# A change to a kernel

A Trainium2 kernel in raw Bass. Each change is traced through the code before it is run; then its result is given, and at the end why.

## The inputs

The reference program's inputs, by name, type and shape:

~~~text
L0_attn_x: float32 [8, 512, 128]
L0_attn_Wg: float32 [128, 128]
L0_attn_bg: float32 [128]
L0_attn_Wi: float32 [128, 128]
L0_attn_bi: float32 [128]
L0_attn_A: float32 [128]
L0_attn_Bp: float32 [128]
L0_attn_Cp: float32 [128]
L0_attn_Dp: float32 [128]
L0_attn_gamma: float32 [128]
L0_attn_beta: float32 [128]
L0_attn_Wfg: float32 [128, 128]
L0_attn_bfg: float32 [128]
L0_attn_Wfu: float32 [128, 128]
L0_attn_bfu: float32 [128]
L0_attn_Wfd: float32 [128, 128]
L0_attn_bfd: float32 [128]
L0_attn_Wo: float32 [128, 128]
L0_attn_bo: float32 [128]
L0_ffn_Wg: float32 [128, 12]
L0_ffn_Wup: float32 [12, 128, 512]
L0_ffn_bup: float32 [12, 512]
L0_ffn_Wdown: float32 [12, 512, 128]
L0_ffn_bdown: float32 [12, 128]
~~~

## The kernel

This version passes the check below. Parts that the changes do not touch are left out, as marked.

~~~python
from contextlib import ExitStack
import concourse.bass as bass
from concourse import mybir
F32 = mybir.dt.float32
BF16 = mybir.dt.bfloat16
U32 = mybir.dt.uint32
I32 = mybir.dt.int32
ALU = mybir.AluOpType
ACT = mybir.ActivationFunctionType
AX = mybir.AxisListType
P = 128
D = 128
HID = 512
C = HID // P
E = 12
EX = E + 1
K = 3
T = 4096
NH = 2
NT = T // P // NH
NQ = NT // 4
NTL = (K * NT * P + E * (P - 1)) // P
NG = (NTL + 3) // 4
CAP = NT * P + P
# ... lines 25 to 31 stand in the diff
RSQRT_SEED = float(0x5F3759DF)
COUNTS = "worked out on the chip from counts of at most a half's tokens"
NPH = 4
TILES = [(n, n % 2, k) for n in range(NPH) for k in range(NTL)]
# ... lines 36 to 78 stand in the diff
        return NG * n + k // 4 + 1
    if k == NTL - 1 and n + 1 < NPH:
        return NG * (n + 1)
    return None
def ring():
    used, last, n = {}, {}, 0
# ... lines 85 to 95 left out
        for step in SLOTS["P"][i]:
# ... lines 97 to 101 left out
class Tick:
    def __init__(self, sem):
        self.sem, self.n = sem, 0
    def on(self, i):
        i.then_inc(self.sem, 1)
        self.n += 1
        return self.n
def macaron_kernel(nc, a, out):
    with ExitStack() as ctx:
        def sb(name, shape, dt=F32):
            return ctx.enter_context(nc.sbuf_tensor(name, shape, dt))
        def sem(name):
            return ctx.enter_context(nc.semaphore(name))
        psum = [ctx.enter_context(nc.psum_tensor(f"ps{i}", [P, 512], F32)) for i in range(8)]
        HB, YB = psum[0:2], psum[2:4]
        xs = [nc.dram_tensor(f"xs{h}", [ROWS, DX[h]], F32, kind="Internal").ap() for h in range(NH)]
        ys = [nc.dram_tensor(f"ys{h}", [NTL * P, D], F32, kind="Internal").ap() for h in range(NH)]
        yk = nc.dram_tensor("yk", [K * NT * P, D], F32, kind="Internal").ap()
        WU = [sb(f"WU{i}", [P, HID]) for i in range(NW)]
        WD = sb("WD", [P, E, HID])
        BU = sb("BU", [P, E * C])
        BD = sb("BD", [P, E * D])
        X = sb("X", [P, NH * NT, D])
        XN = [sb(f"XN{h}", [P, NT, DX[h]]) for h in range(NH)]
# ... lines 126 to 133 left out
        ioei, ioe = sb("ioei", [P, EX], I32), sb("ioe", [P, EX])
        capi, cap = sb("capi", [P, EX], I32), sb("cap", [P, EX])
        ioci, ioc = sb("ioci", [P, NT], I32), sb("ioc", [P, NT])
        iotli, iotl = sb("iotli", [P, NTL], I32), sb("iotl", [P, NTL])
        toki = sb("toki", [P, NT], I32)
        gl = sb("gl", [P, 1])
        one = sb("one", [P, EX])
        pad = sb("pad", [P, DX[1]])
# ... lines 142 to 146 left out
        st6 = [sb(f"st6{c}", [P, 4, 6]) for c in range(NQ)]
        mv = [sb(f"mv{c}", [P, 4, 2]) for c in range(NQ)]
        v1, nr, na, nb = ([sb(f"{n}{c}", [P, 4]) for c in range(NQ)] for n in ("v1", "nr", "na", "nb"))
        IX = [sb(f"IX{c}", [P, 4, 8], U32) for c in range(NQ)]
        WHO = [sb(f"WHO{c}", [P, 4, K]) for c in range(NQ)]
        OH4 = sb("OH4", [P, NQ, K, 4, E], BF16)
        OH = [OH4[:, c] for c in range(NQ)]
        M = [sb(f"M{c}", [P, 4, E], BF16) for c in range(NQ)]
        SLF4, SLD4 = sb("SLF4", [P, NQ, K, 4]), sb("SLD4", [P, NQ, K, 4])
        tk4 = sb("tk4", [P, NQ, K, 4, E])
        SY = [sb(f"SY{h}", [P, NQ, K, 4], U32) for h in range(NH)]
        M01, SL2, tk = sb("M01", [P, 4, E]), sb("SL2", [P, 4, E]), sb("tk", [P, K, 4, E])
        V = [sb(f"V{h}", [P, NT, 8]) for h in range(NH)]
        dV, eV = sb("dV", [P, NT, K]), sb("eV", [P, NT, K])
        sV, rV = sb("sV", [P, NT]), sb("rV", [P, NT])
        WK = [sb(f"WK{h}", [P, NT, K]) for h in range(NH)]
# ... lines 163 to 169 stand in the diff
        eP = [sb(f"eP{n}", [1, E], U32) for n in range(NPH)]
        xl = [sb(f"xl{i}", [P, 4, DX[1]]) for i in range(NXL)]
        xT = [sb(f"xT{i}", [P, 512]) for i in range(2)]
        hT = [sb(f"hT{i}", [P, HID]) for i in range(3)]
        Ys = [sb(f"Ys{i}", [P, 4, D]) for i in range(NYS)]
        eq, dk = sb("eq", [P, 4, 2]), sb("dk", [P, 4])
        row = [sb(f"row{i}", [P, 4], U32) for i in range(NROW)]
        YG = sb("YG", [P, NT, K, D])
        s_x = [sem(f"s_x{i}") for i in range(NH * NQ)]
        s_wg, s_v, s_bur, s_bor, s_b3, s_wdn, s_bd = (sem(n) for n in (
            "s_wg", "s_v", "s_bur", "s_bor", "s_b3", "s_wdn", "s_bd"))
# ... lines 181 to 188 stand in the diff
        s_xl = [sem(f"s_xl{i}") for i in range(NXL)]
# ... lines 190 to 198 stand in the diff
        s_fy = [sem(f"s_fy{q}") for q in range(NQ)]
        xv = a["x"].rearrange("b s d -> (b s) d").rearrange("(t p) d -> p t d", p=P)
        ov = out.rearrange("b s d -> (b s) d").rearrange("(t p) d -> p t d", p=P)
        wup = a["ffn_Wup"].rearrange("e p n -> (e p) n")
# ... lines 203 to 215 left out
        def table(e, t, g, top):
            return nc.values_load_multi_w_load_instructions(
                t[0:1, 4 * g:4 * g + size(g)], engines=(e.engine,), min_val=0, max_val=top,
                skip_runtime_bounds_check_because=COUNTS)[1]
# ... lines 220 to 226 stand in the diff
            e.dma_start(wgate[:], a["ffn_Wg"]).then_inc(s_wg, 16)
            for q in range(1, NQ):
                load_x(q)
            e.dma_start(bur[:], a["ffn_bup"].rearrange("e (c d) -> (e c) d", d=P)).then_inc(s_bur, 16)
# ... lines 231 to 243 left out
            for h in range(NH):
                e.dma_start(xs[h][E * CAP:ROWS, :], pad[:, 0:DX[h]]).then_inc(s_pad[h], 16)
# ... lines 246 to 248 left out
            def load_w(i):
                n, h, k = TILES[i]
                if k % 4 == 0:
                    e.wait_ge(s_tab, n + 1)
                    for j, v in enumerate(table(e, eD[n], k // 4, D * (E - 1))):
                        w_at[j] = v
                if i >= NW:
                    e.wait_ge(s_up, i - NW + 1)
                e.dma_start(WU[i % NW][:], wup[bass.ds(w_at[k % 4], P), :]).then_inc(s_w[i % NW], 16)
            def load_rows(m):
                n, g = m // NG, m % NG
                h = n % 2
                e.wait_ge(s_tab, n + 1)
                at = table(e, eR[n], g, ROWS - P)
                e.wait_ge(s_sc[h], 16 * K * NT * (n // 2 + 1))
                e.wait_ge(s_pad[h], 16 * (1 + E * (n // 2 + 1)))
                if m >= NXL:
                    e.wait_ge(s_xp, m - NXL + 1)
                if m >= 3 * NG + NXL:
# ... lines 268 to 319 stand in the diff
                e.wait_ge(s_cb[q], 3)
                for k in range(K):
                    src = yk.rearrange("(k t p) d -> k p t d", k=K, p=P)[k]
                    e.dma_start(YG[:, 4 * q:4 * q + 4, k, :], src[:, 4 * q:4 * q + 4, :]).then_inc(s_fy[q], 16)
            e.wait_ge(s_fin, 4)
# ... lines 325 to 327 left out
            e.wait_ge(s_fin, 5)
# ... lines 329 to 331 left out
            e.wait_ge(s_fin, 6)
            store(7)
            e.wait_ge(s_out, 16 * NH * NQ)
        @block.gpsimd
        def _(e):
# ... lines 337 to 345 left out
            e.iota(toki[:], [[P, NT]], base=0, channel_multiplier=1).then_inc(s_iota, 1)
# ... lines 347 to 352 left out
            def scatter_x(h, q, p):
                r = 4 * (2 * p + h) + q
                e.wait_ge(s_xn, r + 1)
                e.wait_ge(s_sx, r + 1)
                if p:
                    e.wait_ge(s_xp, NG * (h + 1))
                for j in range(4):
                    for k in range(K):
                        e.indirect_dma_start(
# ... lines 362 to 379 stand in the diff
                e.wait_ge(s_Y, i + 1)
                e.wait_ge(s_row, g + 1)
                e.indirect_dma_start(
                    yk, bass.IndirectOffsetOnAxis(row[g % NROW][:, k % 4:k % 4 + 1], 0),
                    Ys[(3 * NG + g) % NYS][:, k % 4, :], None,
                    bounds_check=K * NT * P - 1, oob_is_err=False).then_inc(s_yk[(3 * NG + g) % NYS], 16)
            for i in range(-1, 3 * NTL):
                for kind, h, q, p in SLOTS["G"][i]:
                    if kind == "K":
# ... lines 389 to 398 stand in the diff
            wd_at = {}
            def bank(step, u=0):
                b, before = USED[step][u]
                if before:
# ... lines 403 to 408 left out
            def side(step):
                kind, h, q, p = step
                r, c = 4 * (2 * p + h) + q + 1, 4 * h + q + 1
                xrq = [XN[h][:, 4 * q + j, 0:D] for j in range(4)]
                if kind == "T":
                    e.wait_ge(s_xn, r)
                    turn4(bank(step), xrq).then_inc(s_tp, 1)
                elif kind == "L":
                    e.wait_ge(s_te, r)
# ... lines 418 to 420 left out
                    i.then_inc(s_lg, 1)
                elif kind == "K":
                    e.wait_ge(s_m, r)
# ... lines 424 to 461 left out
            def turn_x(m):
                n, g = m // NG, m % NG
                ps = bank(("X", m, 0, 0))
                e.wait_ge(s_xl[m % NXL], landed(m))
                for j in range(size(g)):
                    i = e.transpose(ps[:, j * P:(j + 1) * P], xl[m % NXL][:, j, 0:D], ident[:])
                i.then_inc(s_xp, 1)
                e.wait_ge(s_tab, n + 1)
                for j, v in enumerate(table(e, eW[n], g, HID * (E - 1))):
                    wd_at[(m, j)] = v
            def up(i):
                n, h, k = TILES[i]
                m, j = NG * n + k // 4, k % 4
                e.wait_ge(s_w[i % NW], 16 * (i // NW + 1))
                e.wait_ge(s_xh, m + 1)
                if i >= 2:
                    e.wait_ge(s_h, i - 1)
                for c in range(C):
                    x = e.matmul(HB[i % 2][:, c * P:(c + 1) * P], WU[i % NW][:, c * P:(c + 1) * P],
                                 xT[m % 2][:, j * P:(j + 1) * P], start=True, stop=True)
                x.then_inc(s_up, 1)
            def down(i):
                n, h, k = TILES[i]
                r = wd_at.pop((NG * n + k // 4, k % 4))
                e.wait_ge(s_h, i + 1)
                if i >= 2:
                    e.wait_ge(s_Y, i - 1)
                for c in range(C):
                    x = e.matmul(YB[i % 2][:, 0:D], hT[i % 3][:, c * P:(c + 1) * P], WDf[:, bass.ds(r + c * P, P)],
                                 start=(c == 0), stop=(c == C - 1))
                x.then_inc(s_dn, 1)
            e.wait_ge(s_id, 1)
            e.wait_ge(s_bur, 16)
            e.transpose(bank(("B", 0, 0, 0))[:, 0:E * C], bur[:], ident[0:E * C, 0:E * C]).then_inc(s_but, 1)
            e.wait_ge(s_lt, 1)
            e.wait_ge(s_wg, 16)
            for step in SLOTS["P"][-1]:
                side(step)
            turn_x(0)
# ... lines 501 to 516 stand in the diff
                e.matmul(psum[4 + x][:], ident[:], X[:, 4 * g:4 * g + 4, :].rearrange("p t d -> p (t d)"),
                         start=True, stop=False)
                for k in range(K):
# ... lines 520 to 524 left out
        def _(e):
            b_at = {}
            def side(step):
                kind, h, q, p = step
                r, c = 4 * (2 * p + h) + q + 1, 4 * h + q + 1
                xrq = [XN[h][:, 4 * q + j, 0:D] for j in range(4)]
                ps = [psum[b] for b, _ in USED.get(step, [])]
                if kind == "T":
                    e.wait_ge(s_tp, r)
                    e.activation(sT[q][:], ps[0][:], ACT.Copy).then_inc(s_te, 1)
                elif kind == "G":
                    e.wait_ge(s_l1, c)
                    e.wait_ge(s_sc[h], 16 * K * NT)
                    for j in range(4):
# ... lines 539 to 544 stand in the diff
                elif kind in ("A2", "A5"):
                    e.wait_ge(*((s_g2, c) if kind == "A2" else (s_g5, c)))
                    half, whole = (bgh, vec["bg"]) if kind == "A2" else (bfgh, vec["bfg"])
                    e.wait_ge(s_ac, 1)
                    e.activation(tg[q][:], ps[0][:], ACT.Tanh, bias=half[:, 0:1], scale=0.5)
                    e.activation(ag[q][:], ps[0][:], ACT.Identity, bias=whole[:, 0:1]).then_inc(
                        s_a2 if kind == "A2" else s_a5, 1)
                elif kind == "A3":
                    e.wait_ge(s_l3, c)
                    for j in range(4):
                        i = e.activation(xrq[j], ps[0][:, j * P:(j + 1) * P], ACT.Identity, bias=na[q][:, j:j + 1],
                                         scale=nr[q][:, j:j + 1])
                    i.then_inc(s_n3, 1)
# ... lines 558 to 561 left out
                elif kind == "A6":
                    e.wait_ge(s_p6, c)
                    e.activation(sT[q][:], ps[0][:], ACT.Identity, bias=vec["bfd"][:, 0:1], scale=0.5).then_inc(s_e6, 1)
                elif kind == "Z":
                    n = 2 * p + h
                    e.wait_ge(s_dV, n + 1)
                    e.activation(eV[:], dV[:], ACT.Exp).then_inc(s_eV, 1)
                    e.activation(gl[:], gl[:], ACT.Gelu)
            def turn_x(m):
                n, g = m // NG, m % NG
                w = size(g) * P
                e.wait_ge(s_tab, n + 1)
                for j, v in enumerate(table(e, eB[n], g, C * (E - 1))):
                    b_at[(m, j)] = v
                e.wait_ge(s_xp, m + 1)
                if m >= 2:
                    n2, g2 = (m - 2) // NG, (m - 2) % NG
                    e.wait_ge(s_up, NTL * n2 + 4 * g2 + size(g2))
                e.activation(xT[m % 2][:, 0:w], psum[USED[("X", m, 0, 0)][0][0]][:, 0:w], ACT.Copy).then_inc(s_xh, 1)
            def gelu(i):
# ... lines 582 to 586 left out
                for c in range(C):
                    x = e.activation(hT[i % 3][:, c * P:(c + 1) * P], HB[i % 2][:, c * P:(c + 1) * P], ACT.Gelu,
                                     bias=BU[:, bass.ds(b + c, 1)])
                x.then_inc(s_h, 1)
            e.wait_ge(s_but, 1)
            e.activation(BU[:], psum[USED[("B", 0, 0, 0)][0][0]][:, 0:E * C], ACT.Copy).then_inc(s_bu, 1)
            for step in SLOTS["A"][-1]:
                side(step)
            turn_x(0)
# ... lines 596 to 601 stand in the diff
                    side(step)
            for x, q in enumerate((0, 2)):
                e.wait_ge(s_fy[q], 16 * K)
# ... lines 605 to 609 left out
            for x, q in enumerate((0, 2)):
                g = NQ + q
                e.wait_ge(s_fp, x + 1)
                e.activation(X[:, 4 * g:4 * g + 4, :].rearrange("p t d -> p (t d)"), psum[4 + x][:], ACT.Copy
                             ).then_inc(s_fe, 1)
        @block.vector
# ... lines 616 to 625 stand in the diff
                dv.on(i)
                e.wait_ge(s_dv, dv.n)
                dv.on(e.tensor_scalar(v1[q][:], mv[q][:, :, 1], eps, None, ALU.add))
                e.wait_ge(s_dv, dv.n)
                dv.on(e.tensor_scalar(nr[q][:].bitcast(I32), v1[q][:].bitcast(I32), -0.5, RSQRT_SEED, ALU.mult, ALU.add))
                e.wait_ge(s_dv, dv.n)
                dv.on(e.tensor_tensor(na[q][:], v1[q][:], nr[q][:], ALU.mult))
                for n in range(3):
                    e.wait_ge(s_dv, dv.n)
                    dv.on(e.scalar_tensor_tensor(nb[q][:], na[q][:], -0.5, nr[q][:], ALU.mult, ALU.mult))
                    e.wait_ge(s_dv, dv.n)
                    if n < 2:
# ... lines 638 to 659 stand in the diff
                g = 4 * h + q
                xq = [X[:, 4 * g + j, :] for j in range(4)]
                ps = [psum[b] for b, _ in USED.get(step, [])]
                who = XN[1][:, 4 * q:4 * q + 4, D:D + K] if h else WHO[q][:]
                if kind == "N":
                    if p == 0:
# ... lines 666 to 676 stand in the diff
                    e.wait_ge(s_lg, r)
                    if p:
                        e.wait_ge(s_sc[h], 16 * K * NT)
# ... lines 680 to 697 left out
                    e.tensor_tensor(M[q][:], M01[:], OH[q][:, 2, :, :], ALU.add).then_inc(s_m, 1)
                elif kind == "K":
                    ct = ps[0]
                    before = cap[:, 0:E] if q == 0 else RC[h][:, (q - 1) % 2, :]
                    e.wait_ge(s_ct, r)
                    if p:
                        e.wait_ge(s_sc[h], 16 * K * NT)
# ... lines 705 to 709 left out
                    dv.on(e.tensor_tensor(
                        tk[:, :, :, :].rearrange("p k t e -> p k (t e)"),
                        OH[q][:, :, :, :].rearrange("p k t e -> p k (t e)"),
                        SL2[:, :, :].rearrange("p t e -> p (t e)").rearrange("p (o n) -> p o n", o=1).to_broadcast(
                            [P, K, 4 * E]), ALU.mult))
                    e.wait_ge(s_dv, dv.n)
# ... lines 716 to 726 stand in the diff
                    e.wait_ge(s_a2, c)
                    e.scalar_tensor_tensor(ag[q][:], i2[:], vec["bi"][:, 0:1], ag[q][:], ALU.add, ALU.mult).then_inc(s_c1, 1)
                    e.wait_ge(s_c1, c)
                    dv.on(e.scalar_tensor_tensor(tg[q][:], tg[q][:], 1.0, ag[q][:], ALU.add, ALU.mult))
                elif kind == "C2":
                    e.wait_ge(s_dv, dv.n)
                    dv.on(e.tensor_tensor_scan(sT[q][:], vec["A"][:, 0:1].to_broadcast([P, 512]), tg[q][:], 0.0,
                                               ALU.mult, ALU.add))
                    dv.on(e.tensor_scalar(ag[q][:], tg[q][:], cD[:, 0:1], None, ALU.mult))
                    e.wait_ge(s_dv, dv.n)
                    e.scalar_tensor_tensor(sT[q][:], sT[q][:], cB[:, 0:1], ag[q][:], ALU.mult, ALU.add).then_inc(s_c2, 1)
# ... lines 738 to 745 stand in the diff
                    e.wait_ge(s_a5, c)
                    dv.on(e.scalar_tensor_tensor(ag[q][:], i5[:], vec["bfu"][:, 0:1], ag[q][:], ALU.add, ALU.mult))
                    e.wait_ge(s_dv, dv.n)
                    e.scalar_tensor_tensor(tg[q][:], tg[q][:], 1.0, ag[q][:], ALU.add, ALU.mult).then_inc(s_u5, 1)
                elif kind == "A7":
# ... lines 751 to 820 stand in the diff
                if n == 3:
                    e.wait_ge(s_xl[m % NXL], landed(m))
                    dv.on(e.tensor_tensor(
                        eq[:, 0:k, :], xl[m % NXL][:, 0:k, D + 1:D + K],
                        EF[n][:, 4 * g:4 * g + k].rearrange("p (j o) -> p j o", o=1).to_broadcast([P, k, 2]), ALU.is_equal))
                    e.wait_ge(s_dv, dv.n)
                    dv.on(e.scalar_tensor_tensor(dk[:, 0:k], eq[:, 0:k, 1], 2.0, eq[:, 0:k, 0], ALU.mult, ALU.add))
                    e.wait_ge(s_dv, dv.n)
                    if g >= NROW:
                        e.wait_ge(*stored(m - NROW))
                    e.scalar_tensor_tensor(row[g % NROW][:, 0:k], dk[:, 0:k], float(NT * P), xl[m % NXL][:, 0:k, DX[1] - 1],
                                           ALU.mult, ALU.add).then_inc(s_row, 1)
                for j, v in enumerate(table(e, eD[n], g, D * (E - 1))):
                    bd_at[(m, j)] = v
            def bias_down(i):
                n, h, k = TILES[i]
                e.wait_ge(s_dn, i + 1)
                m = NG * n + k // 4
                if k % 4 == 0 and m >= NYS:
                    e.wait_ge(*stored(m - NYS))
                e.tensor_tensor(Ys[m % NYS][:, k % 4, :], YB[i % 2][:, 0:D], BD[:, bass.ds(bd_at.pop((m, k % 4)), D)],
                                ALU.add).then_inc(s_Y, 1)
# ... lines 843 to 847 left out
            e.memset(pad[:, DX[1] - 1:DX[1]], OUTSIDE).then_inc(s_cst, 1)
# ... lines 849 to 855 left out
            for n in range(3):
                e.tensor_copy(bob[n][:], bor[n][:]).then_inc(s_bp, 1)
                e.wait_ge(s_bp, 2 * n + 1)
                if n < 2:
                    e.tensor_tensor(bor[n + 1][:], bor[n][:], bob[n][:], ALU.subtract).then_inc(s_bp, 1)
# ... lines 861 to 866 left out
            e.tensor_scalar(cD[:], vec["Dp"][:], 0.5, None, ALU.mult)
            dv.on(e.tensor_tensor(bc[:], vec["Bp"][:], vec["Cp"][:], ALU.mult))
            e.wait_ge(s_dv, dv.n)
# ... lines 870 to 879 stand in the diff
            for q in (1, 3):
                g = NQ + q
                e.wait_ge(s_fy[q], 16 * K)
                for k in range(K):
                    for j in range(4):
# ... lines 885 to 888 left out
                        if k == K - 1 and j == 3:
                            i.then_inc(s_fin, 1)
# ... lines 891 to 911 left out
~~~

## The check

Each version is built for the chip and then run in the instruction-level simulator with its race detector on. The run must end, and the outputs must be finite and agree with the reference within bounds. A version can fail by a data race, a semaphore race, a deadlock, NaN or inf, wrong values, a read of memory that it has not written, or a refusal by the build. The simulator fills memory that was never written with NaN and refuses most reads of bytes that still belong to an earlier tile.

## Change 1, to the kernel above

~~~diff
--- before.py
+++ after.py
@@ -25,7 +25,7 @@
 ROWS = E * CAP + P
 DX = (D, D + 4)
 OUTSIDE = 1.0e5
-NW = 4
+NW = 6
 NXL = 3
 NYS = 6
 NROW = 7
@@ -36,43 +36,57 @@
 NI = len(TILES)
 def size(g):
     return min(4, NTL - 4 * g)
-FIRST = [("V", "N", 0), ("PA", "T", 0), ("V", "N", 1), ("PV", "L", 0), ("PA", "T", 1), ("PVG", "K", 0), ("V", "N", 2),
-         ("PV", "L", 1), ("PA", "T", 2), ("PVG", "K", 1), ("V", "N", 3), ("PV", "L", 2), ("PA", "T", 3),
+FIRST = [("VA", "N", 0), ("PA", "T", 0), ("VA", "N", 1), ("PV", "L", 0), ("PA", "T", 1), ("PVG", "K", 0), ("VA", "N", 2),
+         ("PV", "L", 1), ("PA", "T", 2), ("PVG", "K", 1), ("VA", "N", 3), ("PV", "L", 2), ("PA", "T", 3),
          ("PVG", "K", 2), ("PV", "L", 3), ("PVG", "K", 3)]
-ROUTE = [("V", "N", 0), ("PA", "T", 1), ("PV", "L", 3), ("PVG", "K", 5)]
-CHAIN = [("G", "Y", 0), ("V", "G0", 0), ("V", "G1", 1), ("V", "G2", 2), ("V", "S1", 3), ("A", "G", 4), ("PA", "A1", 5),
-         ("PA", "A2", 6), ("V", "C1", 7), ("V", "C2", 8), ("P", "A3", 9), ("V", "S3", 9), ("A", "A3", 10),
-         ("PA", "A4", 11), ("PA", "A5", 12), ("V", "U5", 13), ("PA", "A6", 14), ("PV", "A7", 15), ("V", "N", 16),
-         ("PA", "T", 18), ("PV", "L", 19), ("PVG", "K", 21)]
-CHAIN_AT = (9, 16, 23, 30)
-TABLE_AT = (42, 53, 53)
-FINAL_AT = (14, 28, 42)
+ROUTE = [("V", "N", 0), ("V", "N'", 1), ("A", "N", 2), ("PA", "T", 3), ("PV", "L", 4), ("PVG", "K", 6)]
+ROUTE_AT = (2, 9, 16, 23)
+CHAIN = [("V", "G0", -4), ("V", "G1", -3), ("V", "G2", -1), ("V", "G3", 0), ("V", "S1", 1), ("A", "G", 2), ("PA", "A1", 3),
+         ("PA", "A2", 4), ("V", "C1", 5), ("V", "C2", 6), ("P", "A3", 7), ("V", "S3", 7), ("V", "S3'", 8), ("A", "A3", 9),
+         ("PA", "A4", 10), ("PA", "A5", 11), ("V", "U5", 12), ("PA", "A6", 13), ("PV", "A7", 14), ("V", "N", 15),
+         ("V", "N'", 16), ("A", "N", 17), ("PA", "T", 18), ("PV", "L", 19), ("PVG", "K", 20)]
+CHAIN_AT = (14, 20, 26, 32)
+TABLES = [("V", "Z0", 0), ("A", "Z", 1), ("V", "Z1", 1), ("V", "Z2", 2), ("V", "Z3", 3), ("V", "Z4", 4)]
+TABLES_AT = (30, 53, 53)
+FINAL_AT = tuple(10 + (17 * t) // 4 for t in range(NT))
 def schedule():
-    slots = {x: {i: [] for i in range(-1, NI + 3)} for x in "PAVGS"}
+    slots = {x: {i: [] for i in range(-1, NI)} for x in "PAVGS"}
     def put(engines, i, kind, h, q, p):
         for x in engines:
             slots[x][i].append((kind, h, q, p))
+    def tables(i, h, p):
+        for engines, kind, at in TABLES:
+            put(engines, i + at, kind, h, 0, p)
+        for x in range(E // 2):
+            put("S", i + 1 + x if i + x + 1 < NTL * (2 * p + h) else NTL * (2 * p + h) - 1, "P", h, x, p)
     for engines, kind, q in FIRST:
         put(engines, -1, kind, 0, q, 0)
-    put("VAS", -1, "Z", 0, 0, 0)
+        if kind == "N":
+            put("V", -1, "N'", 0, q, 0)
+    for engines, kind, _ in TABLES:
+        put(engines, -1, kind, 0, 0, 0)
+    for x in range(E // 2):
+        put("S", -1, "P", 0, x, 0)
     for q in range(NQ):
         for engines, kind, at in ROUTE:
-            put(engines, 4 + 9 * q + at, kind, 1, q, 0)
-    put("VAS", TABLE_AT[0], "Z", 1, 0, 0)
+            put(engines, ROUTE_AT[q] + at, kind, 1, q, 0)
+    tables(TABLES_AT[0], 1, 0)
     for n in (1, 2):
         h = n - 1
         for q in range(NQ):
-            put("G", NTL * n + 4, "Y", h, q, 0)
-            for engines, kind, at in CHAIN[1:]:
+            put("G", NTL * n, "Y", h, q, 0)
+        for q in range(NQ):
+            for engines, kind, at in CHAIN:
                 put(engines, NTL * n + CHAIN_AT[q] + at, kind, h, q, 1)
-        put("VAS", NTL * n + TABLE_AT[n], "Z", h, 0, 1)
-    for q in range(NQ):
-        at = NTL * 3 + FINAL_AT[q] if q < 3 else NI + 2
-        for k in range(K):
-            put("V", at, f"F{k}", 0, q, 1)
+        tables(NTL * n + TABLES_AT[n], h, 1)
+    for t in range(NT):
+        put("V", NTL * 3 + min(FINAL_AT[t], NTL - 1), f"F{t % 4}", 0, t // 4, 1)
     return slots
 SLOTS = schedule()
 RING = {"T": 1, "L": 1, "K": 1, "A1": 1, "A2": 2, "A3": 1, "A4": 1, "A5": 2, "A6": 1, "A7": 1}
+def downs(i):
+    k = TILES[i][2]
+    return [i - 2, i - 1, i] if k == NTL - 1 else [i - 2] if k >= 2 else []
 def next_group(i):
     n, _, k = TILES[i]
     if k % 4 == 0 and k // 4 + 1 < NG:
@@ -163,7 +177,7 @@
         SX = [sb(f"SX{h}", [P, K, NT], U32) for h in range(NH)]
         RC = [sb(f"RC{h}", [P, 2, E]) for h in range(NH)]
         cnt, nte, end, base, dlt = (sb(n, [P, EX]) for n in ("cnt", "nte", "end", "base", "dlt"))
-        gt, ge = sb("gt", [P, E, NT]), sb("ge", [P, NTL, EX])
+        gt, ge, stp = sb("gt", [P, E, NT]), sb("ge", [P, NTL, E]), sb("stp", [P, E])
         ei, RF, RR = sb("ei", [P, NTL]), sb("RF", [1, NTL]), sb("RR", [1, NTL])
         EF = [sb(f"EF{n}", [P, NTL]) for n in range(NPH)]
         eB, eD, eW, eR = ([sb(f"{x}{n}", [1, NTL], U32) for n in range(NPH)] for x in ("eB", "eD", "eW", "eR"))
@@ -181,8 +195,8 @@
         s_dv, s_pool = sem("s_dv"), sem("s_pool")
         s_iota, s_id, s_lt, s_cst, s_bp, s_ac, s_but, s_bu = (sem(n) for n in (
             "s_iota", "s_id", "s_lt", "s_cst", "s_bp", "s_ac", "s_but", "s_bu"))
-        s_xn, s_tp, s_te, s_lg, s_m, s_ct, s_sx, s_tab, s_dV, s_eV, s_sy = (sem(n) for n in (
-            "s_xn", "s_tp", "s_te", "s_lg", "s_m", "s_ct", "s_sx", "s_tab", "s_dV", "s_eV", "s_sy"))
+        s_xn, s_tp, s_te, s_lg, s_m, s_ct, s_sx, s_tab, s_dV, s_eV, s_sy, s_ep = (sem(n) for n in (
+            "s_xn", "s_tp", "s_te", "s_lg", "s_m", "s_ct", "s_sx", "s_tab", "s_dV", "s_eV", "s_sy", "s_ep"))
         s_sc = [sem(f"s_sc{h}") for h in range(NH)]
         s_pad = [sem(f"s_pad{h}") for h in range(NH)]
         s_w = [sem(f"s_w{i}") for i in range(NW)]
@@ -190,9 +204,10 @@
         s_xp, s_xh, s_row, s_up, s_h, s_dn, s_Y = (sem(n) for n in (
             "s_xp", "s_xh", "s_row", "s_up", "s_h", "s_dn", "s_Y"))
         s_ys, s_yk = ([sem(f"{n}{i}") for i in range(NYS)] for n in ("s_ys", "s_yk"))
-        s_yg, s_cb = ([sem(f"{n}{q}") for q in range(NQ)] for n in ("s_yg", "s_cb"))
-        s_l1, s_n1, s_t1, s_e1, s_g2, s_i2, s_a2, s_c1, s_c2, s_t3, s_l3, s_n3 = (sem(n) for n in (
-            "s_l1", "s_n1", "s_t1", "s_e1", "s_g2", "s_i2", "s_a2", "s_c1", "s_c2", "s_t3", "s_l3", "s_n3"))
+        s_yg = [sem(f"s_yg{t}") for t in range(NT)]
+        s_cb = [sem(f"s_cb{q}") for q in range(NQ)]
+        s_l1, s_l2, s_n1, s_t1, s_e1, s_g2, s_i2, s_a2, s_c1, s_c2, s_t3, s_l3, s_n3 = (sem(n) for n in (
+            "s_l1", "s_l2", "s_n1", "s_t1", "s_e1", "s_g2", "s_i2", "s_a2", "s_c1", "s_c2", "s_t3", "s_l3", "s_n3"))
         s_t4, s_e4, s_g5, s_i5, s_a5, s_u5, s_p6, s_e6, s_p7, s_X = (sem(n) for n in (
             "s_t4", "s_e4", "s_g5", "s_i5", "s_a5", "s_u5", "s_p6", "s_e6", "s_p7", "s_X"))
         s_fin, s_out, s_fs, s_fp, s_fe = (sem(n) for n in ("s_fin", "s_out", "s_fs", "s_fp", "s_fe"))
@@ -220,7 +235,7 @@
         block = ctx.enter_context(nc.Block())
         @block.sync
         def _(e):
-            w_at = {}
+            w_at, pad_at = {}, {}
             def load_x(q):
                 e.dma_start(X[:, 4 * q:4 * q + 4, :], xv[:, 4 * q:4 * q + 4, :]).then_inc(s_x[q], 16)
             load_x(0)
@@ -268,52 +283,51 @@
                     e.wait_ge(s_row, g - NXL + 1)
                 for j in range(size(g)):
                     e.dma_start(xl[m % NXL][:, j, 0:DX[h]], xs[h][bass.ds(at[j], P), :]).then_inc(s_xl[m % NXL], 16)
-            def pads(h, p):
+            def pads(h, x, p):
                 n = 2 * p + h
-                e.wait_ge(s_tab, n + 1)
-                _, at = nc.values_load_multi_w_load_instructions(
-                    eP[n][0:1, :], engines=(e.engine,), min_val=0, max_val=E * CAP - P,
-                    skip_runtime_bounds_check_because=COUNTS)
+                if x % 2 == 0:
+                    e.wait_ge(s_ep, n + 1)
+                    _, at = nc.values_load_multi_w_load_instructions(
+                        eP[n][0:1, 2 * x:2 * x + 4], engines=(e.engine,), min_val=0, max_val=E * CAP - P,
+                        skip_runtime_bounds_check_because=COUNTS)
+                    for j in range(4):
+                        pad_at[j] = at[j]
                 if p:
                     e.wait_ge(s_xp, NG * (h + 1))
-                for x in range(E):
-                    e.dma_start(xs[h][bass.ds(at[x], P), :], pad[:, 0:DX[h]]).then_inc(s_pad[h], 16)
+                for j in (0, 1):
+                    e.dma_start(xs[h][bass.ds(pad_at[2 * (x % 2) + j], P), :], pad[:, 0:DX[h]]).then_inc(s_pad[h], 16)
             def store_y(m):
                 n, g = m // NG, m % NG
                 if n == 2 and g == 0:
-                    for q in range(NQ):
-                        e.wait_ge(s_yg[q], 16 * 4 * K)
+                    for t in range(NT):
+                        e.wait_ge(s_yg[t], 16 * K)
                 e.wait_ge(s_Y, NTL * n + 4 * g + size(g))
                 e.dma_start(ys[n % 2].rearrange("(j p) d -> p j d", p=P)[:, 4 * g:4 * g + size(g), :],
                             Ys[m % NYS][:, 0:size(g), :]).then_inc(s_ys[m % NYS], 16)
             def store(g):
                 e.dma_start(ov[:, 4 * g:4 * g + 4, :], X[:, 4 * g:4 * g + 4, :]).then_inc(s_out, 16)
-            pads(0, 0)
-            load_w(0)
-            load_w(1)
+            for step in SLOTS["S"][-1]:
+                pads(*step[1:])
+            for i in range(4):
+                load_w(i)
             load_rows(0)
             load_rows(1)
             for i, (n, h, k) in enumerate(TILES):
-                for kind, sh, q, p in SLOTS["S"][i]:
-                    if kind == "Z":
-                        pads(sh, p)
-                if n == 3 and k in FINAL_AT and k != FINAL_AT[0]:
-                    q = FINAL_AT.index(k)
-                    e.wait_ge(s_fin, q)
-                    store(q - 1)
+                for step in SLOTS["S"][i]:
+                    pads(*step[1:])
+                for q in range(1, NQ):
+                    if n == 3 and k == FINAL_AT[4 * q]:
+                        e.wait_ge(s_fin, q)
+                        store(q - 1)
                 m = NG * n + k // 4
                 if k % 4 == 0 and k // 4 + 2 < NG:
                     load_rows(m + 2)
+                if i + 4 < NI:
+                    load_w(i + 4)
+                if n < 3 and k % 4 == 2 and 1 <= k // 4 < NG - 1:
+                    store_y(m - 1)
                 if n + 1 < NPH and k in (NTL - 3, NTL - 2):
                     load_rows(NG * (n + 1) + k - (NTL - 3))
-                if i + 2 < NI:
-                    load_w(i + 2)
-                if 3 <= i < 3 * NTL + 3:
-                    n3, h3, k3 = TILES[i - 3]
-                    if k3 % 4 == 3 or k3 == NTL - 1:
-                        store_y(NG * n3 + k3 // 4)
-            e.wait_ge(s_fin, 3)
-            store(2)
             for m in range(4 * NG - NYS, 4 * NG):
                 e.wait_ge(*stored(m))
             for q in range(NQ):
@@ -362,18 +376,17 @@
                             xs[h], bass.IndirectOffsetOnAxis(SX[h][:, k, 4 * q + j:4 * q + j + 1], 0),
                             XN[h][:, 4 * q + j, :], None, bounds_check=E * CAP - 1, oob_is_err=False
                         ).then_inc(s_sc[h], 16)
-            def gather_y(n, t):
+            def gather_y(n, t, k):
                 h, q = n % 2, t // 4
-                if t == 0:
+                if t == 0 and k == 0:
                     e.wait_ge(s_sy, n + 1)
                     for m in range(NG * (n + 1) - NYS, NG * (n + 1)):
                         e.wait_ge(*stored(m))
-                if n and t % 4 == 0:
+                if n and t % 4 == 0 and k == 0:
                     e.wait_ge(s_cb[q], n)
-                for k in range(K):
-                    e.indirect_dma_start(
-                        YG[:, t, k, :], None, ys[h], bass.IndirectOffsetOnAxis(SY[h][:, q, k, t % 4:t % 4 + 1], 0),
-                        bounds_check=NTL * P - 1, oob_is_err=False).then_inc(s_yg[q], 16)
+                e.indirect_dma_start(
+                    YG[:, t, k, :], None, ys[h], bass.IndirectOffsetOnAxis(SY[h][:, q, k, t % 4:t % 4 + 1], 0),
+                    bounds_check=NTL * P - 1, oob_is_err=False).then_inc(s_yg[t], 16)
             def scatter_y(i):
                 n, h, k = TILES[i]
                 g = k // 4
@@ -389,10 +402,14 @@
                         scatter_x(h, q, p)
                     elif kind == "Y":
                         for t in range(4 * q, 4 * q + 4):
-                            gather_y(h, t)
+                            for k in range(K):
+                                gather_y(h, t, k)
             for x in range(NTL):
-                for t in range((x * 6) // 17, min(NT, (x * 6 + 6) // 17)):
-                    gather_y(2, t)
+                if x < K * NT:
+                    gather_y(2, x // K, x % K)
+                if x >= 3:
+                    scatter_y(3 * NTL + x - 3)
+            for x in range(NTL - 3, NTL):
                 scatter_y(3 * NTL + x)
         @block.tensor
         def _(e):
@@ -501,16 +518,14 @@
             e.wait_ge(s_b3, 48)
             e.wait_ge(s_wdn, 16 * E)
             e.wait_ge(s_v, 16 * (len(vec) + len(wat)))
-            for i in range(NI + 2):
-                if i < NI:
-                    up(i)
-                if i >= 2:
-                    down(i - 2)
-                if i < NI:
-                    if next_group(i) is not None:
-                        turn_x(next_group(i))
-                    for step in SLOTS["P"][i]:
-                        side(step)
+            for i in range(NI):
+                up(i)
+                for x in downs(i):
+                    down(x)
+                if next_group(i) is not None:
+                    turn_x(next_group(i))
+                for step in SLOTS["P"][i]:
+                    side(step)
             for x, q in enumerate((0, 2)):
                 g = NQ + q
                 e.wait_ge(*drained(LAST[x]))
@@ -539,6 +554,14 @@
                         i = e.activation(xrq[j], X[:, 16 * h + 4 * q + j, :], ACT.Identity, bias=na[q][:, j:j + 1],
                                          scale=nr[q][:, j:j + 1])
                     i.then_inc(s_n1, 1)
+                elif kind == "N":
+                    e.wait_ge(s_l2, r)
+                    if p:
+                        e.wait_ge(s_sc[h], 16 * K * NT)
+                    for j in range(4):
+                        i = e.activation(xrq[j], X[:, 16 * h + 4 * q + j, :], ACT.Identity, bias=na[q][:, j:j + 1],
+                                         scale=nr[q][:, j:j + 1])
+                    i.then_inc(s_xn, 1)
                 elif kind == "A1":
                     e.wait_ge(s_t1, c)
                     e.activation(sT[q][:], ps[0][:], ACT.Copy).then_inc(s_e1, 1)
@@ -596,6 +619,12 @@
             e.wait_ge(s_bu, 1)
             for i in range(NI):
                 gelu(i)
+                n, h, k = TILES[i]
+                if k == NTL - 1 and n < 3:
+                    for g in (NG - 2, NG - 1):
+                        e.wait_ge(s_Y, NTL * n + 4 * g + size(g))
+                        e.dma_start(ys[n % 2].rearrange("(j p) d -> p j d", p=P)[:, 4 * g:4 * g + size(g), :],
+                                    Ys[(NG * n + g) % NYS][:, 0:size(g), :]).then_inc(s_ys[(NG * n + g) % NYS], 16)
                 if next_group(i) is not None:
                     turn_x(next_group(i))
                 for step in SLOTS["A"][i]:
@@ -616,10 +645,9 @@
         def _(e):
             dv = Tick(s_dv)
             bd_at = {}
-            def stats(q, src, eps):
-                for j in range(4):
-                    i = e.bn_stats(st6[q][:, j, :], src[j])
-                dv.on(i)
+            def stat(q, j, src):
+                dv.on(e.bn_stats(st6[q][:, j, :], src))
+            def norm(q, eps, s):
                 e.wait_ge(s_dv, dv.n)
                 for j in range(4):
                     i = e.bn_aggr(mv[q][:, j, :], st6[q][:, j, :])
@@ -638,22 +666,19 @@
                         dv.on(e.scalar_tensor_tensor(na[q][:], nb[q][:], 1.5, na[q][:], ALU.add, ALU.mult))
                     dv.on(e.scalar_tensor_tensor(nr[q][:], nb[q][:], 1.5, nr[q][:], ALU.add, ALU.mult))
                 e.wait_ge(s_dv, dv.n)
-            def combine(n, q, k):
-                h = n % 2
-                g = 4 * h + q
-                if k == 0:
-                    e.wait_ge(s_yg[q], 16 * 4 * K * (n + 1))
-                e.wait_ge(s_dv, dv.n)
-                for j in range(4):
-                    i = e.scalar_tensor_tensor(X[:, 4 * g + j, :], YG[:, 4 * q + j, k, :], WK[h][:, 4 * q + j, k:k + 1],
-                                               X[:, 4 * g + j, :], ALU.mult, ALU.add)
-                    if j < 3:
+                e.scalar_tensor_tensor(na[q][:], mv[q][:, :, 0], -1.0, nr[q][:], ALU.mult, ALU.mult).then_inc(s, 1)
+            def combine(n, t):
+                h, q = n % 2, t // 4
+                x = X[:, NT * h + t, :]
+                e.wait_ge(s_yg[t], 16 * K * (n + 1))
+                for k in range(K):
+                    i = e.scalar_tensor_tensor(x, YG[:, t, k, :], WK[h][:, t, k:k + 1], x, ALU.mult, ALU.add)
+                    if k == K - 1 and t % 4 == 3:
+                        i.then_inc(s_cb[q], 1)
+                        e.wait_ge(s_cb[q], n + 1)
+                    else:
                         dv.on(i)
-                i.then_inc(s_cb[q] if k == K - 1 else s_dv, 1)
-                if k == K - 1:
-                    e.wait_ge(s_cb[q], n + 1)
-                else:
-                    dv.n += 1
+                        e.wait_ge(s_dv, dv.n)
             def side(step):
                 kind, h, q, p = step
                 r, c = 4 * (2 * p + h) + q + 1, 4 * h + q + 1
@@ -666,11 +691,10 @@
                         e.wait_ge(s_x[g], 16)
                     else:
                         e.wait_ge(s_X, c)
-                    stats(q, xq, 1e-5)
-                    for j in range(4):
-                        i = e.tensor_scalar(XN[h][:, 4 * q + j, 0:D], xq[j], mv[q][:, j, 0:1], nr[q][:, j:j + 1],
-                                            ALU.subtract, ALU.mult)
-                    i.then_inc(s_xn, 1)
+                    for j in range(4):
+                        stat(q, j, xq[j])
+                elif kind == "N'":
+                    norm(q, 1e-5, s_l2)
                 elif kind == "L":
                     lg = ps[0]
                     v = V[h][:, 4 * q:4 * q + 4, :]
@@ -716,11 +740,12 @@
                     dv.on(e.tensor_reduce(SLF4[:, q], tk[:], AX.X, ALU.add))
                     e.wait_ge(s_dv, dv.n)
                     e.tensor_copy(SX[h][:, :, 4 * q:4 * q + 4], SLF4[:, q]).then_inc(s_sx, 1)
-                elif kind in ("G0", "G1", "G2"):
-                    combine(h, q, int(kind[1]))
+                elif kind in ("G0", "G1", "G2", "G3"):
+                    j = int(kind[1])
+                    combine(h, 4 * q + j)
+                    stat(q, j, xq[j])
                 elif kind == "S1":
-                    stats(q, xq, 1e-5)
-                    e.scalar_tensor_tensor(na[q][:], mv[q][:, :, 0], -1.0, nr[q][:], ALU.mult, ALU.mult).then_inc(s_l1, 1)
+                    norm(q, 1e-5, s_l1)
                 elif kind == "C1":
                     i2 = psum[USED[("A2", h, q, p)][1][0]]
                     e.wait_ge(s_i2, c)
@@ -738,8 +763,10 @@
                 elif kind == "S3":
                     t3 = psum[USED[("A3", h, q, p)][0][0]]
                     e.wait_ge(s_t3, c)
-                    stats(q, [t3[:, j * P:(j + 1) * P] for j in range(4)], 1e-3)
-                    e.scalar_tensor_tensor(na[q][:], mv[q][:, :, 0], -1.0, nr[q][:], ALU.mult, ALU.mult).then_inc(s_l3, 1)
+                    for j in range(4):
+                        stat(q, j, t3[:, j * P:(j + 1) * P])
+                elif kind == "S3'":
+                    norm(q, 1e-3, s_l3)
                 elif kind == "U5":
                     i5 = psum[USED[("A5", h, q, p)][1][0]]
                     e.wait_ge(s_i5, c)
@@ -751,70 +778,71 @@
                     e.wait_ge(s_p7, c)
                     x4 = X[:, 4 * g:4 * g + 4, :]
                     e.tensor_tensor(x4, x4, ps[0][:, :].rearrange("p (t d) -> p t d", d=D), ALU.add).then_inc(s_X, 1)
-                elif kind == "Z":
-                    tail(h, p)
-                elif kind in ("F0", "F1", "F2"):
-                    combine(2, q, int(kind[1]))
-                    if kind == "F2":
+                elif kind in ("F0", "F1", "F2", "F3"):
+                    combine(2, 4 * q + int(kind[1]))
+                    if kind == "F3":
                         e.tensor_copy(gl[:], one[:, 0:1]).then_inc(s_fin, 1)
-            def tail(h, p):
+                else:
+                    tables(kind, h, p)
+            def tables(kind, h, p):
                 n = 2 * p + h
-                last = RC[h][:, (NQ - 1) % 2, :]
                 e.wait_ge(s_dv, dv.n)
-                e.tensor_tensor(dV[:], V[h][:, :, 0:K], V[h][:, :, 0:1].to_broadcast([P, NT, K]), ALU.subtract
-                                ).then_inc(s_dV, 1)
-                dv.on(e.tensor_tensor(cnt[:, 0:E], last, cap[:, 0:E], ALU.subtract))
-                e.wait_ge(s_dv, dv.n)
-                e.tensor_copy(eP[n][:], last[0:1, :])
-                dv.on(e.tensor_tensor(
-                    gt[:], cnt[:, 0:E].rearrange("p (e o) -> p e o", o=1).to_broadcast([P, E, NT]),
-                    ioc[:, :].rearrange("p (o t) -> p o t", o=1).to_broadcast([P, E, NT]), ALU.is_gt))
-                e.wait_ge(s_dv, dv.n)
-                dv.on(e.tensor_reduce(nte[:, 0:E], gt[:], AX.X, ALU.add))
-                e.wait_ge(s_dv, dv.n)
-                dv.on(e.tensor_tensor_scan(end[:], one[:], nte[:], 0.0, ALU.mult, ALU.add))
-                e.wait_ge(s_dv, dv.n)
-                dv.on(e.tensor_tensor(base[:], end[:], nte[:], ALU.subtract))
-                dv.on(e.tensor_tensor(
-                    ge[:, :, 0:E], iotl[:, :].rearrange("p (i o) -> p i o", o=1).to_broadcast([P, NTL, E]),
-                    end[:, 0:E].rearrange("p (o e) -> p o e", o=1).to_broadcast([P, NTL, E]), ALU.is_ge))
-                e.wait_ge(s_dv, dv.n - 1)
-                dv.on(e.scalar_tensor_tensor(dlt[:], base[:], float(P), cap[:], ALU.mult, ALU.subtract))
-                e.wait_ge(s_dv, dv.n)
-                dv.on(e.tensor_reduce(EF[n][:], ge[:, :, 0:E], AX.X, ALU.add))
-                e.wait_ge(s_dv, dv.n)
-                dv.on(e.tensor_scalar(ei[:], EF[n][:], float(E - 1), None, ALU.min))
-                dv.on(e.tensor_tensor(
-                    ge[0:1], EF[n][0:1, :].rearrange("p (i o) -> p i o", o=1).to_broadcast([1, NTL, EX]),
-                    ioe[0:1, :].rearrange("p (o e) -> p o e", o=1).to_broadcast([1, NTL, EX]), ALU.is_equal))
-                e.wait_ge(s_dv, dv.n)
-                dv.on(e.tensor_tensor(
-                    ge[0:1], ge[0:1], dlt[0:1, :].rearrange("p (o e) -> p o e", o=1).to_broadcast([1, NTL, EX]), ALU.mult))
-                e.tensor_scalar(eB[n][:], ei[0:1, :], float(C), None, ALU.mult)
-                e.tensor_scalar(eD[n][:], ei[0:1, :], float(D), None, ALU.mult)
-                e.tensor_scalar(eW[n][:], ei[0:1, :], float(HID), None, ALU.mult)
-                e.wait_ge(s_dv, dv.n)
-                dv.on(e.tensor_reduce(RF[:], ge[0:1], AX.X, ALU.add))
-                e.wait_ge(s_dv, dv.n)
-                dv.on(e.scalar_tensor_tensor(RR[:], iotl[0:1, :], float(P), RF[:], ALU.mult, ALU.subtract))
-                e.wait_ge(s_dv, dv.n)
-                e.tensor_scalar(eR[n][:], RR[:], float(E * CAP), None, ALU.min).then_inc(s_tab, 1)
-                if n < 3:
+                if kind == "Z0":
+                    last = RC[h][:, (NQ - 1) % 2, :]
+                    e.tensor_tensor(dV[:], V[h][:, :, 0:K], V[h][:, :, 0:1].to_broadcast([P, NT, K]), ALU.subtract
+                                    ).then_inc(s_dV, 1)
+                    dv.on(e.tensor_tensor(cnt[:, 0:E], last, cap[:, 0:E], ALU.subtract))
+                    e.wait_ge(s_dv, dv.n)
+                    e.tensor_copy(eP[n][:], last[0:1, :]).then_inc(s_ep, 1)
                     dv.on(e.tensor_tensor(
-                        tk4[:].rearrange("p q k t e -> p (q k t) e"), OH4[:].rearrange("p q k t e -> p (q k t) e"),
-                        dlt[:, 0:E].rearrange("p (o e) -> p o e", o=1).to_broadcast([P, NQ * K * 4, E]), ALU.mult))
-                    e.wait_ge(s_dv, dv.n)
-                    dv.on(e.tensor_reduce(SLD4[:], tk4[:], AX.X, ALU.add))
-                    e.wait_ge(s_dv, dv.n)
-                    e.tensor_tensor(SY[h][:], SLF4[:], SLD4[:], ALU.add).then_inc(s_sy, 1)
-                e.wait_ge(s_eV, n + 1)
-                dv.on(e.tensor_reduce(sV[:], eV[:], AX.X, ALU.add))
-                e.wait_ge(s_dv, dv.n)
-                dv.on(e.reciprocal(rV[:], sV[:]))
-                e.wait_ge(s_dv, dv.n)
-                dv.on(e.scalar_tensor_tensor(
-                    WK[h][:], eV[:], 0.5, rV[:, :].rearrange("p (t o) -> p t o", o=1).to_broadcast([P, NT, K]),
-                    ALU.mult, ALU.mult))
+                        gt[:], cnt[:, 0:E].rearrange("p (e o) -> p e o", o=1).to_broadcast([P, E, NT]),
+                        ioc[:, :].rearrange("p (o t) -> p o t", o=1).to_broadcast([P, E, NT]), ALU.is_gt))
+                    e.wait_ge(s_dv, dv.n)
+                    dv.on(e.tensor_reduce(nte[:, 0:E], gt[:], AX.X, ALU.add))
+                    e.wait_ge(s_dv, dv.n)
+                    dv.on(e.tensor_tensor_scan(end[:], one[:], nte[:], 0.0, ALU.mult, ALU.add))
+                    e.wait_ge(s_dv, dv.n)
+                    dv.on(e.tensor_tensor(base[:], end[:], nte[:], ALU.subtract))
+                    e.wait_ge(s_dv, dv.n)
+                    dv.on(e.scalar_tensor_tensor(dlt[:], base[:], float(P), cap[:], ALU.mult, ALU.subtract))
+                    e.wait_ge(s_dv, dv.n)
+                    dv.on(e.tensor_tensor(stp[:], dlt[:, 1:EX], dlt[:, 0:E], ALU.subtract))
+                elif kind == "Z1":
+                    dv.on(e.tensor_tensor(
+                        ge[:], iotl[:, :].rearrange("p (i o) -> p i o", o=1).to_broadcast([P, NTL, E]),
+                        end[:, 0:E].rearrange("p (o e) -> p o e", o=1).to_broadcast([P, NTL, E]), ALU.is_ge))
+                    e.wait_ge(s_dv, dv.n)
+                    dv.on(e.tensor_reduce(EF[n][:], ge[:], AX.X, ALU.add))
+                elif kind == "Z2":
+                    dv.on(e.tensor_tensor(
+                        ge[0:1], ge[0:1], stp[0:1, :].rearrange("p (o e) -> p o e", o=1).to_broadcast([1, NTL, E]), ALU.mult))
+                    dv.on(e.tensor_scalar(ei[:], EF[n][:], float(E - 1), None, ALU.min))
+                    e.wait_ge(s_dv, dv.n - 1)
+                    dv.on(e.tensor_reduce(RF[:], ge[0:1], AX.X, ALU.add))
+                elif kind == "Z3":
+                    dv.on(e.scalar_tensor_tensor(RR[:], iotl[0:1, :], float(P), RF[:], ALU.mult, ALU.subtract))
+                    e.tensor_scalar(eB[n][:], ei[0:1, :], float(C), None, ALU.mult)
+                    e.tensor_scalar(eD[n][:], ei[0:1, :], float(D), None, ALU.mult)
+                    e.tensor_scalar(eW[n][:], ei[0:1, :], float(HID), None, ALU.mult)
+                    e.wait_ge(s_dv, dv.n)
+                    e.tensor_scalar(eR[n][:], RR[:], float(E * CAP), None, ALU.min).then_inc(s_tab, 1)
+                elif kind == "Z4":
+                    if n < 3:
+                        dv.on(e.tensor_tensor(
+                            tk4[:].rearrange("p q k t e -> p (q k t) e"), OH4[:].rearrange("p q k t e -> p (q k t) e"),
+                            dlt[:, 0:E].rearrange("p (o e) -> p o e", o=1).to_broadcast([P, NQ * K * 4, E]), ALU.mult))
+                        e.wait_ge(s_dv, dv.n)
+                        dv.on(e.tensor_reduce(SLD4[:], tk4[:], AX.X, ALU.add))
+                        e.wait_ge(s_dv, dv.n)
+                        e.tensor_tensor(SY[h][:], SLF4[:], SLD4[:], ALU.add).then_inc(s_sy, 1)
+                    e.wait_ge(s_eV, n + 1)
+                    dv.on(e.tensor_reduce(sV[:], eV[:], AX.X, ALU.add))
+                    e.wait_ge(s_dv, dv.n)
+                    dv.on(e.reciprocal(rV[:], sV[:]))
+                    e.wait_ge(s_dv, dv.n)
+                    dv.on(e.scalar_tensor_tensor(
+                        WK[h][:], eV[:], 0.5, rV[:, :].rearrange("p (t o) -> p t o", o=1).to_broadcast([P, NT, K]),
+                        ALU.mult, ALU.mult))
             def turn_x(m):
                 n, g = m // NG, m % NG
                 k = size(g)
@@ -870,10 +898,10 @@
             e.tensor_scalar(cB[:], bc[:], 0.5, None, ALU.mult).then_inc(s_ac, 1)
             e.wait_ge(s_bd, 16)
             turn_x(0)
-            for i in range(NI + 3):
-                if 2 <= i < NI + 2:
-                    bias_down(i - 2)
-                if i < NI and next_group(i) is not None:
+            for i in range(NI):
+                for x in downs(i):
+                    bias_down(x)
+                if next_group(i) is not None:
                     turn_x(next_group(i))
                 for step in SLOTS["V"][i]:
                     side(step)
~~~

### Trace

1. Diff, in order.
 - `NW` goes from 4 to 6: two more `WU` buffers and `s_w` semaphores.
 - Schedule: N is split into N, N' and an ACT N; CHAIN is re-timed; Z becomes Z0 to Z4; pads become six "P" steps on sync; F runs per t; `FINAL_AT` is now computed; `downs` is new.
 - Tiles and semaphores: `ge` shrinks and `stp` is new; `s_ep` and `s_l2` are new; `s_yg` is now per t.
 - Sync: `pads` writes two rows per step from `pad_at`; `store_y` moves to k%4==2; the old tail `store(2)` goes.
 - GpSimd: `gather_y` takes a k, and `scatter_y` lags by 3.
 - PE and DVE loops follow `downs`; ACT has a new "N" and stores the last two groups of each n<3.
 - DVE: `stat`, `norm`, a per-t `combine`, and `tables` split by kind.

2. Constants. NT = 4096/128/2 = 16, NQ = 4. NTL = (6144 + 1524)//128 = 59. NG = 15, size(14) = 3, NI = 236.

3. Space and semaphores. `WU` adds 2*2048 = 4096 B per partition, `stp` adds 48 B, and `ge` loses 59*4 = 236 B. The total cannot be formed from the printed lines; the growth is small. Semaphores grow by 2 + 12 + 2 = 16, and the printed ones come to roughly 120 of the 256 on the core, of which some are reserved.

4. `load_w(i + 4)` with six buffers. Could it overwrite a `WU` still in use? It waits `s_up >= i - NW + 1` for its own index. Tile 6 waits for `s_up` 1, meaning up(0) has finished; tile 235 waits for 230. That is the buffer's previous user. Closed.

5. `downs`. For k=0,1 nothing; k=2 gives tile 0; k=57 gives 55; k=58 gives 56, 57, 58. Each tile appears once, and PE and DVE use the same order. Could up(59) and down stall? up(59) waits `s_h` 58. down(58) waits `s_h` 59, given by gelu(58) from up(58), already issued. No cycle.

6. ACT stores at k=58. They wait `s_Y` for groups 13 and 14, the last being 59*(n+1). DVE reaches these in `downs(58)`, before its turn_x and side steps, and PE also performs its downs first. Sync covers groups 0 to 12 (k//4 from 1 to 13, storing m-1). So each group is stored once. Both queues increment `s_ys[m % NYS]`, but `bias_down` waits `stored(m - NYS)` before refilling that slot, which orders increments to one semaphore. Closed, with `stored` itself left out.

7. ACT "N". It waits `s_l2 >= r`, and `norm` increments `s_l2` on the write of `na`. For h=0, p=0, r runs 1 to 4; h=1 gives 5 to 8; p=1 gives 9 to 16. Does DVE rewrite `na[q]` while ACT reads? DVE's later L waits `s_lg`, which follows PE's T after `s_xn`, so ACT's read is over. The operands are SBUF. Closed.

8. Tables. The passing code multiplied a one-hot by `dlt`; now `ge * stp` is summed. `stp[e] = dlt[e+1] - dlt[e]`, so the sum over the first c experts is dlt[c] - dlt[0]. dlt[0] = base[0]*P - cap[0] = -cap[0]. The contents of `cap` are left out; if expert 0 starts at zero the sum is dlt[c]. Z2 reads `ge` after the opening `e.wait_ge(s_dv, dv.n)`. Nothing contrary is seen.

9. Sync pads. For the table at n=1, `tables(59 + 53, 0, 1)`, so i = 112 and the limit is NTL*2 = 118. The steps land at x=0 in 113, x=1 in 114, x=2 in 115, x=3 in 116, x=4 in 117, and x=5 (118 is not below 118) in 117. Is each issued before something on the same queue waits for it? TILES[115] has n=1, k=56 = NTL-3, so sync there calls `load_rows(30)`.

10. In `load_rows(30)`, n=2, h=0, and `e.wait_ge(s_pad[h], 16 * (1 + E * (n // 2 + 1)))` is 16*(1+24) = 400. Increments issued on sync by then: 1 for the row block, 12 for p=0, and x=0,1,2 of p=1 giving 6. That is 19*16 = 304. The remaining six pads are in slots 116 and 117 of the same sync program, after this wait. Could another engine raise `s_pad[0]`? Printed increments come only from sync, and the "P" steps are put only into "S". Lines 246 to 248 are left out, but the p=0 threshold of 13 increments already matches the printed ones. In the old version all twelve pads went out at slot 112, ahead of 115. So sync waits for increments that it would issue itself later.

11. The p=0 cases do not share this. For h=0 all six steps are at -1, before `load_rows(0)`. For h=1 they are at 31 to 36, and its first rows load at slot 56. The h=1, p=1 case repeats the fault: i = 171, pads at 172 to 176 with the last two in 176, load at 174.

12. Final stores. `FINAL_AT[12]` = 10 + 204//4 = 61, but k never exceeds 58, so `k == FINAL_AT[4 * q]` cannot hold for q=3. `store(2)` was its body, and the tail `store(2)` is deleted. The last wait `s_out` of 16*8 appears to be one store short, with lines 325 to 327 and 329 to 331 unseen and unaltered. This would also stall, later.

13. `gather_y(2, x // K, x % K)` for x<48 gives all 48 gathers; `scatter_y` covers x-3 to 55, then 56 to 58. `combine` waits `16*K*(n+1)` on its own `s_yg[t]`. Closed.

14. Weighing. The stall of step 10 is certain on every schedule, since one in-order queue awaits its own later DMAs, and it is met in the second phase. Step 12 is a second stall. No race found precedes them. The expected result is that the run cannot end: sync sits at `s_pad[0] >= 400`, weights stop, and the other engines follow.

Verdict before the run: it deadlocks (chance of passing: 3 in 100).

### Result

The version deadlocked.

~~~text
DeadlockException: Deadlock detected!
simulate(): machine quiescent with 13 timeline(s) still parked — deadlock:
  Core 0: SP waits for an instruction of its own.
  Core 0: SP is stuck at I-2392 (EventSemaphore, just before kernel.py:285): s_pad0 (Sem139) is 304 and must be >= 400. SP I-2418 (DMACopy, kernel.py:298) would add 16, but comes 10 instructions after this wait, on the same engine; 5 more instructions would add to it.
  Core 0: DVE is stuck at I-25948 (EventSemaphore, just before kernel.py:869): s_dn (Sem155) is 118 and must be >= 119. PE I-11060 (Matmult, kernel.py:507) would add 1, but comes 34 instructions after I-10982, where PE is stuck; 117 more instructions would add to it.
  Core 0: ACT is stuck at I-19746 (EventSemaphore, just before kernel.py:603): s_xp (Sem150) is 30 and must be >= 31. PE I-10985 (Matmult, kernel.py:484) would add 1, but comes 3 instructions after I-10982, where PE is stuck; 29 more instructions would add to it.
  Core 0: PE is stuck at I-10982 (Matmult, kernel.py:484): s_xl0 (Sem147) is 640 and must be >= 704. SP I-2397 (DMACopy, kernel.py:285) would add 16, but comes 2 instructions after I-2392, where SP is stuck; 39 more instructions would add to it.
  Core 0:
~~~

## Trying a fix

Step 10 found it: SP holds `s_pad0` at 304 and wants 400, with I-2418 and five more behind the wait. The last slot for pads must be the one of `load_rows`, both halves. Step 12's unreachable `store(2)` is the same slip, so the sync test needs the schedule's clamp.

~~~diff
--- before.py
+++ after.py
@@ -59,5 +59,5 @@
             put(engines, i + at, kind, h, 0, p)
         for x in range(E // 2):
-            put("S", i + 1 + x if i + x + 1 < NTL * (2 * p + h) else NTL * (2 * p + h) - 1, "P", h, x, p)
+            put("S", min(i + 1 + x, NTL * (2 * p + h) - 3), "P", h, x, p)
     for engines, kind, q in FIRST:
         put(engines, -1, kind, 0, q, 0)
@@ -317,5 +317,5 @@
                     pads(*step[1:])
                 for q in range(1, NQ):
-                    if n == 3 and k == FINAL_AT[4 * q]:
+                    if n == 3 and k == min(FINAL_AT[4 * q], NTL - 1):
                         e.wait_ge(s_fin, q)
                         store(q - 1)
~~~

The late pads fall in slots 113 to 115 and 172 to 174. Sync runs them before `load_rows` of the same slot, so all 25 increments precede the wait for 400. They need `s_ep`, raised one slot earlier. `store(2)` now follows `s_fin` 3 at k = 58, after F3 at 56. Nothing is added in space. The risk is an error in the last two phases, which the first run never reached. Chance of passing: 83 in 100.

The patched version passed the check.

The pass confirms that pads in slots up to 115 and 174 end the stall; it was not run on a chip. Both hunks ran together, so the clamp on `store(2)` is not proven alone. The patch cures, giving up the spread over 116 and 117: four steps share slot 115.

"must be the one of `load_rows`" is too strict: an earlier slot serves. "the same slip" is wrong: `store(2)` was never issued. "never reached" fails for DVE: `s_dn` 119 belongs to slot 120.

## Why change 1 failed

The deciding rule is that an engine cannot pass a wait satisfied only by its own later instructions; it comes from the message and the code. Before the change, one "Z" step on sync issued all twelve pads in the tables' slot, ahead of the next load. A chip would likely hang too: the Trainium skill's debugging page lists unsatisfiable semaphore waits as a cause of hangs (not run).

The trace in hindsight. One wording in step 1 is false: each `pads` step issues two DMAs of `P` rows each, not two rows; nothing later rests on it. Step 10 decided the case and holds. Its open doubt, whether the left-out lines raise `s_pad[0]` further, is settled by the value in the message.

Step 12's second fault was never reached in the failing run, and no run tested it alone. In the patched version the comparison became `min(FINAL_AT[4 * q], NTL - 1)`, which is 58 for q=3.

Step 6 leaned on the left-out `stored`, step 8 on the left-out contents of `cap`, and step 12 on left-out final stores.

To carry over. When a block of DMAs is spread over later slots of an in-order engine's program, count the increments issued before each wait on their semaphore in that same program. When a slot table is recomputed, check that each value compared with a loop index lies within that index's range.
